# State scan of the first chunk of each sequence: paired scans over two units, with the step-size row and semaphores that support them

A Trainium2 kernel in raw Bass, reviewed for correctness before it was run.

## The reference

~~~python
import numpy as np
import jax
import jax.numpy as jnp
def _softmax(x, axis=-1):
    return jax.nn.softmax(x, axis=axis)
def _gelu(x):
    return jax.nn.gelu(x, approximate=True)
def _silu(x):
    return jax.nn.silu(x)
def _sigmoid(x):
    return jax.nn.sigmoid(x)
def _layernorm(x, axis=-1, eps=1e-05):
    m = jnp.mean(x, axis=axis, keepdims=True)
    v = jnp.var(x, axis=axis, keepdims=True)
    return (x - m) / jnp.sqrt(v + eps)
def _scatter_add(tgt, idx, src, axis=0):
    return tgt.at[idx].add(src)
def _segment_sum(src, seg, n):
    return jax.ops.segment_sum(src, seg, n)
kernel_name = 'mk_recurrent_d1_jaxref_r8_8d5eb6'
def setup_inputs(seed: int=0):
    np.random.seed(seed)
    _w = jnp.asarray
    def _L0_attn_setup():
        import jax, jax.numpy as jnp
        import numpy as np
        H = 512
        D_IN = 1024
        N = 16
        K = 4
        R = 32
        EPS = 1e-06
        def rms_forward(x, eps=EPS):
            xf = x.astype(jnp.float32)
            var = jnp.mean(xf * xf, axis=-1, keepdims=True)
            return (xf * jax.lax.rsqrt(var + eps)).astype(x.dtype)
        key = jax.random.key(seed)
        ks = jax.random.split(key, 10)
        s = 0.02
        hidden_states = jax.random.normal(ks[0], (2, 128, H), dtype=jnp.float32)
        W_in = jax.random.normal(ks[1], (2 * D_IN, H), dtype=jnp.float32) * s
        conv_w = jax.random.normal(ks[2], (D_IN, K), dtype=jnp.float32) * 0.2
        conv_b = jax.random.normal(ks[3], (D_IN,), dtype=jnp.float32) * 0.02
        W_x = jax.random.normal(ks[4], (R + 2 * N, D_IN), dtype=jnp.float32) * s
        W_dt = jax.random.normal(ks[5], (D_IN, R), dtype=jnp.float32) * s
        b_dt = jax.random.normal(ks[6], (D_IN,), dtype=jnp.float32) * 0.02
        A_log = jnp.log(jnp.broadcast_to(jnp.arange(1, N + 1, dtype=jnp.float32)[None, :], (D_IN, N)))
        D = jnp.ones((D_IN,), dtype=jnp.float32)
        W_out = jax.random.normal(ks[7], (H, D_IN), dtype=jnp.float32) * s
        return {'hidden_states': hidden_states, 'W_in': W_in, 'conv_w': conv_w, 'conv_b': conv_b, 'W_x': W_x, 'W_dt': W_dt, 'b_dt': b_dt, 'A_log': A_log, 'D': D, 'W_out': W_out}
    _L0_attn_in = _L0_attn_setup()
    def _L0_ffn_setup():
        import jax, jax.numpy as jnp
        import numpy as np
        TOP_K = 2
        key = jax.random.key(seed)
        k1, k2, k3 = jax.random.split(key, 3)
        B, S, H, O, E = (32, 1, 512, 512, 8)
        x = jax.random.normal(k1, (B, S, H), dtype=jnp.float32)
        gate_w = jax.random.normal(k2, (H, E), dtype=jnp.float32) * 0.02
        expert_w = jax.random.normal(k3, (E, H, O), dtype=jnp.float32) * 0.02
        return {'x': x, 'gate_w': gate_w, 'expert_w': expert_w}
    _L0_ffn_in = _L0_ffn_setup()
    _d = {'L0_attn_hidden_states': _L0_attn_in['hidden_states'], 'L0_attn_W_in': _L0_attn_in['W_in'], 'L0_attn_conv_w': _L0_attn_in['conv_w'], 'L0_attn_conv_b': _L0_attn_in['conv_b'], 'L0_attn_W_x': _L0_attn_in['W_x'], 'L0_attn_W_dt': _L0_attn_in['W_dt'], 'L0_attn_b_dt': _L0_attn_in['b_dt'], 'L0_attn_A_log': _L0_attn_in['A_log'], 'L0_attn_D': _L0_attn_in['D'], 'L0_attn_W_out': _L0_attn_in['W_out'], 'L0_ffn_gate_w': _L0_ffn_in['gate_w'], 'L0_ffn_expert_w': _L0_ffn_in['expert_w']}
    _x0 = _d['L0_attn_hidden_states']
    _d['L0_attn_hidden_states'] = jax.random.normal(jax.random.fold_in(jax.random.key(seed), 1), (2, 1024, 512), dtype=_x0.dtype)
    del _x0
    return _d
def reference(L0_attn_hidden_states, L0_attn_W_in, L0_attn_conv_w, L0_attn_conv_b, L0_attn_W_x, L0_attn_W_dt, L0_attn_b_dt, L0_attn_A_log, L0_attn_D, L0_attn_W_out, L0_ffn_gate_w, L0_ffn_expert_w):
    def _L0_attn_ref(hidden_states, W_in, conv_w, conv_b, W_x, W_dt, b_dt, A_log, D, W_out):
        import jax, jax.numpy as jnp
        import numpy as np
        H = 512
        D_IN = 1024
        N = 16
        K = 4
        R = 32
        EPS = 1e-06
        def rms_forward(x, eps=EPS):
            xf = x.astype(jnp.float32)
            var = jnp.mean(xf * xf, axis=-1, keepdims=True)
            return (xf * jax.lax.rsqrt(var + eps)).astype(x.dtype)
        b, L, _ = hidden_states.shape
        proj = hidden_states @ W_in.T
        x, gate = (proj[..., :D_IN], proj[..., D_IN:])
        xpad = jnp.pad(x, ((0, 0), (K - 1, 0), (0, 0)))
        xc = conv_b
        for j in range(K):
            xc = xc + conv_w[:, j] * xpad[:, j:j + L, :]
        x = jax.nn.silu(xc)
        ssm = x @ W_x.T
        ts, Bm, Cm = (ssm[..., :R], ssm[..., R:R + N], ssm[..., R + N:])
        ts = rms_forward(ts)
        Bm = rms_forward(Bm)
        Cm = rms_forward(Cm)
        dt = jax.nn.softplus(ts @ W_dt.T + b_dt)
        A = -jnp.exp(A_log.astype(jnp.float32))
        def step(state, inp):
            dt_t, B_t, C_t, u_t = inp
            dA = jnp.exp(dt_t[..., None] * A)
            state = state * dA + (dt_t * u_t)[..., None] * B_t[:, None, :]
            y = jnp.einsum('bdn,bn->bd', state, C_t)
            return (state, y)
        init = jnp.zeros((b, D_IN, N), dtype=jnp.float32)
        xs = (dt.transpose(1, 0, 2), Bm.transpose(1, 0, 2), Cm.transpose(1, 0, 2), x.transpose(1, 0, 2))
        _, ys = jax.lax.scan(step, init, xs)
        y = ys.transpose(1, 0, 2) + x * D
        y = y * jax.nn.silu(gate)
        return y @ W_out.T
    def _L0_ffn_ref(x, gate_w, expert_w):
        import jax, jax.numpy as jnp
        import numpy as np
        TOP_K = 2
        E = expert_w.shape[0]
        gate_logits = jnp.einsum('bsh,he->bse', x, gate_w)
        top_vals, top_idx = jax.lax.top_k(gate_logits, TOP_K)
        probs = jax.nn.softmax(top_vals, axis=-1)
        onehot = jax.nn.one_hot(top_idx, E, dtype=x.dtype)
        w_e = jnp.einsum('bsk,bske->bse', probs, onehot)
        expert_out = jnp.einsum('bsh,eho->bseo', x, expert_w)
        out = jnp.einsum('bseo,bse->bso', expert_out, w_e)
        return out
    x = L0_attn_hidden_states
    xn = _layernorm(x, axis=-1)
    s = _L0_attn_ref(xn, L0_attn_W_in, L0_attn_conv_w, L0_attn_conv_b, L0_attn_W_x, L0_attn_W_dt, L0_attn_b_dt, L0_attn_A_log, L0_attn_D, L0_attn_W_out)
    g = _silu(_L0_ffn_ref(xn, L0_ffn_gate_w, L0_ffn_expert_w))
    x = x + s * g
    return x
_drawn_inputs = setup_inputs
def setup_inputs(seed=0):
    import zlib
    import numpy as np
    out = dict(_drawn_inputs(seed))
    spreads = {'L0_attn_D': (1.0, 0.6)}
    factors = {'L0_attn_W_in': 5.904,
     'L0_attn_conv_w': 5.01,
     'L0_attn_conv_b': 8.0,
     'L0_attn_W_x': 5.56,
     'L0_attn_W_dt': 8.0,
     'L0_attn_b_dt': 8.0,
     'L0_attn_A_log': 8.0,
     'L0_attn_W_out': 5.007,
     'L0_ffn_gate_w': 5.901,
     'L0_ffn_expert_w': 5.058}
    for name, (base, spread) in spreads.items():
        noise = np.random.default_rng([zlib.crc32(name.encode()), seed]).standard_normal(out[name].shape)
        drawn = base * np.exp(spread * noise) if base else spread * noise
        out[name] = jnp.asarray(drawn.astype(out[name].dtype))
    for name, factor in factors.items():
        out[name] = (out[name] * factor).astype(out[name].dtype)
    return out
~~~

## The kernel before

This version passed the check below.

Parts that the change does not touch are left out, as marked.

~~~python
from contextlib import ExitStack
import concourse.bass as bass
from concourse import mybir
F32 = mybir.dt.float32
I32 = mybir.dt.int32
ALU = mybir.AluOpType
ACT = mybir.ActivationFunctionType
AX_X = mybir.AxisListType.X
P = 128
BATCH, SEQ, H = 2, 1024, 512
D_IN, N, K, R, E = 1024, 16, 4, 32, 8
TOK = BATCH * SEQ
TC = 512
NCH = TOK // TC
PER_ROW = SEQ // TC
NT = D_IN // P
HK = H // P
TT = TC // P
NG = 4
NQ = N // NG
CH = P // NG
NR = P // CH
UNITS = NR * NQ
SSM = R + 2 * N
ONES_ROW = 64
RMS_EPS, LN_EPS = 1e-6, 1e-5
LNEXP, SILU = "natural_log_exp_and_others", "silu_and_others"
TILES = NCH * NT
QUADS = NQ * TILES
RING = 4
LAST_NORMS = 12
VECTOR_TURNS = (7, 8, 9)
WARM = 26
REP = 16 * NR
RT = SEQ // P
SLOTS = 2 * RT + E - 1
ROWS = SLOTS * P
CONSTS = 2 * P + SLOTS + RT + P + BATCH * (E + 1)
FOUR_QUADS = (4, 6, 20, 22)
POOL_QUADS = {n: (0, 1, 2, 3) if n in FOUR_QUADS else (0, 1, 2) for n in range(TILES) if 2 <= n % (PER_ROW * NT) < 14}
POOL_QUADS[15], POOL_QUADS[30] = (0, 1), (0,)
SLOT_STEPS = ({2: (0, 1), 3: (2, 3), 4: (4, 5), 5: (6, 7), 6: (8, 9), 7: (10, 11), 8: (12, None), 9: (13, 14), 10: (15, 16), 11: (17, 18), 12: (19, 20), 13: (21, 22)},
              {2: (None, 0), 3: (1, 2), 4: (3, 4), 5: (5, 6), 6: (7, 8), 7: (9, 10), 8: (11, 12), 9: (13, 14), 10: (15, 16), 11: (17, 18), 12: (19, 20), 13: (21, 22)})
LATE_PUTS = [(2, 0), (2, 2), (11, 2), (12, 0), (12, 2), (13, 0), (13, 2), (13, 3)]
VECTOR_LOG = (0, 1, 2, 3, 4, 5, 7, 8, 10, 11, 12, 16, 17, 18, 19, 21, 23, 24, 26, 27, 28, 29, 31)
EARLY_X = {3: 1, 4: 3, 5: 5, 6: 7}
LATE_X = {2: 0, 3: 2, 4: 4, 5: 6}
def act_turns(k):
    return sum(j not in VECTOR_TURNS for j in range(k))
def vector_turns(k):
    return k - act_turns(k)
def pe_log(k):
    return 2 <= k < TILES and k not in VECTOR_LOG
def pe_logs(k):
    return sum(pe_log(j) for j in range(k))
def slots_at(c, t):
    return SLOT_STEPS[c // PER_ROW].get(NT * (c % PER_ROW) + t, (None, None))
# ... lines 58 to 61 left out
def pool_pairs(m):
    return sum(on_pool(k) for k in range(m))
def on_pool(m):
    return m % NQ in POOL_QUADS.get(m // NQ, ())
def dve_pairs(m):
# ... lines 67 to 71 left out
def scan_moe(nc, x, wx_in, wg_in, wdt_in, wxp, wring, gate_w, means, a_log, conv_w, conv_b, d_skip,
             token_ids, route_consts, bc_dram, rep_rows, xn_rows, xnT_rows, order, slot_rows, s_rows, out):
    with ExitStack() as ctx:
        def sb(name, *shape, dtype=F32):
            return ctx.enter_context(nc.sbuf_tensor(name, [P, *shape], dtype))
        def ps(name, *shape):
            return ctx.enter_context(nc.psum_tensor(name, [P, *shape], F32))
        def sem(name):
            return ctx.enter_context(nc.semaphore(name))
        xnT = sb("xnT", 2, HK, TC)
        w_out = sb("w_out", NT, H)
        drive = sb("drive", RING, NR, TC)
        rep = sb("rep", 2, NR, 2, TC)
        w_ring = sb("w_ring", 2, HK, H)
        w_x = sb("w_x", HK, P)
# ... lines 87 to 99 left out
        dtu = sb("dtu", 2, TC)
        dt, u = dtu[:, 0, :], dtu[:, 1, :]
        dt_in = sb("dt_in", TC)
        x_slot = sb("x_slot", 2, H)
        xT_slot = sb("xT_slot", HK, P)
        y_slot = sb("y_slot", H)
        res = sb("res", H)
        state = sb("state", NT * UNITS)
        a_neg = sb("a_neg", NT * UNITS)
        cw, cb, dsk = sb("cw", NT * K), sb("cb", NT), sb("dsk", NT)
# ... lines 110 to 142 left out
        pair_buf = [x_slot[:, 0, :], xT_slot[:, :, :].rearrange("p k m -> p (k m)"), y_slot[:, :], res[:, :]]
        sc = ps("sc_ps", NR, TC)
        y_ps, x_ps, dt_ps, f_ps = ps("y_ps", TC), ps("x_ps", TC), ps("dt_ps", TC), ps("f_ps", TC)
        pos, count = f_ps[:, 0:P], f_ps[:, P:P + BATCH * E]
        tiles, tile1 = (f_ps[:, lo:lo + BATCH * (E + 1)].rearrange("p (b e) -> p b e", e=E + 1) for lo in (160, 192))
# ... lines 148 to 152 left out
        def x_bank(j):
            return (x_ps[:, :], sc[:, 2, :], sc[:, 3, :])[j % 3] if j < NT else x_ps[:, :]
        def padded(j):
            if j >= NT or j % 3 == 0:
                return x_pad[:, :]
            return drive[:, 1 + j % 3, 0:2, :].rearrange("p r t -> p (r t)")[:, 0:TC + K - 1]
        def first_rows(c, i):
            return moe[:, i, :] if c < NCH - 1 else xy[:, 0, i, :]
        def second_rows(c, i):
            return pair_buf[i] if c < NCH - 1 else xy[:, 0, TT + i, :]
        def out_bank(c, i):
            if c < NCH - 1:
                return x_ps[:, :] if i % 2 == 0 else f_ps[:, :]
            return (x_ps[:, :], dt_ps[:, :], f_ps[:, :], sc[:, 0, :])[i]
        def gate_bank(c, t):
            return x_ps if t == NT - 1 and c < NCH - 1 else dt_ps
        def ssm_bank(c):
            return dt_ps if c == 0 else x_ps
        def mean_bank(c):
            return x_ps if c == 0 else dt_ps
        def residual(c, i):
            return w_ring[:, 1, i, :] if c < NCH - 1 else xnT[:, 0, i, :]
        def turn_bank(k):
            return (sc[:, 0, :], sc[:, 1, :], y_ps[:, :], f_ps[:, :])[k % 4]
        def turned(k):
            c, j = divmod(k, TT)
# ... lines 179 to 203 left out
        id_zero, id_ok = sem("id_zero"), sem("id_ok")
        stack_ok = sem("stack_ok")
        a_exp, a_ok = sem("a_exp"), sem("a_ok")
        dve_link, act_link = sem("dve_link"), sem("act_link")
        ln_v, ln_r = sem("ln_v"), sem("ln_r")
        xn_ok = sem("xn_ok")
        tr_mm, tr_ev, tr_dv = sem("tr_mm"), sem("tr_ev"), sem("tr_dv")
        rs_ok = sem("rs_ok")
        lgT_mm, lgT_ok, lg_mm = sem("lgT_mm"), sem("lgT_ok"), sem("lg_mm")
        lg_d, lg_e = sem("lg_d"), sem("lg_e")
        pick_ok, pos_mm = sem("pick_ok"), sem("pos_mm")
        slot_ok, prob_ok = sem("slot_ok"), sem("prob_ok")
        tok_zero = sem("tok_zero")
        s_zero, s_xn = sem("s_zero"), sem("s_xn")
        s_scat, s_list = [sem(f"s_scat{b}") for b in range(BATCH)], sem("s_list")
        s_gx = [sem(f"s_gx{s}") for s in range(2)]
        xt_mm, xt_ev = sem("xt_mm"), sem("xt_ev")
        s_ys = sem("s_ys")
        s_pair = [sem(f"s_pair{i}") for i in range(TT)]
        scaled, comb_ok, comb_last = sem("scaled"), sem("comb_ok"), sem("comb_last")
        diag_ok, skip_mm = sem("diag_ok"), sem("skip_mm")
        x_mm, x_ev = sem("x_mm"), sem("x_ev")
        pad_ok, tap_ok, halo_ok = sem("pad_ok"), sem("tap_ok"), sem("halo_ok")
        conv_ok, x_ok = sem("conv_ok"), sem("x_ok")
        g_mm, g_ok = sem("g_mm"), sem("g_ok")
        ssm_mm, sq_ok, mean_mm = sem("ssm_mm"), sem("sq_ok"), sem("mean_mm")
        ssm_r, dtin_ok = sem("ssm_r"), sem("dtin_ok")
        dt_mm = sem("dt_mm")
        abs_ok, exp_ok, ln_ok = sem("abs_ok"), sem("exp_ok"), sem("ln_ok")
        relu_ok, w_ok, log_mm = sem("relu_ok"), sem("w_ok"), sem("log_mm")
        sp_ok, dt_ok, dt_cp = sem("sp_ok"), sem("dt_ok"), sem("dt_cp")
        decay_ok, drive_ok, scan_ok = sem("decay_ok"), sem("drive_ok"), sem("scan_ok")
        state_ok = sem("state_ok")
        first_half = sem("first_half")
        low_ok, high_ok, pool_ok = sem("low_ok"), sem("high_ok"), sem("pool_ok")
        sum_ok = sem("sum_ok")
        gated = sem("gated")
        f_mm, f_ev = sem("f_mm"), sem("f_ev")
        moe_ok = sem("moe_ok")
        o_mm, o_mul, o_add = sem("o_mm"), sem("o_mul"), sem("o_add")
        kept_mul, last_add = sem("kept_mul"), sem("last_add")
        x_t = x.rearrange("(n p) h -> n p h", p=P)
        out_t = out.rearrange("(n p) h -> n p h", p=P)
        w_rows = wring.rearrange("e p k m -> (e p) k m")
        block = ctx.enter_context(nc.Block())
        def column(t, q, r):
            return t * UNITS + q * NR + r
        def low_done(eng, m):
            if on_pool(m):
                eng.wait_ge(pool_ok, pool_pairs(m + 1))
            else:
                eng.wait_ge(low_ok, dve_pairs(m + 1))
        def drives_done(eng, count):
            eng.wait_ge(drive_ok, count)
        def rep_landed(eng, k):
            for h in range(2):
                eng.wait_ge(s_rep[k % 2][h], REP // 2 * (k // 2 + 1))
        @block.sync
        def _(sp):
            for i in range(TT // 2):
                sp.dma_start(x_in[:, i, :], x_t[i]).then_inc(s_x0[i], 16)
# ... lines 265 to 312 left out
            def spread(k):
                sp.wait_ge(s_dtu, 16 * (k + 1))
                if k >= 2:
                    sp.wait_ge(decay_ok, UNITS * (k - 1))
                    drives_done(sp, NQ * (k - 1))
                for r in range(NR):
                    rows = rep_rows[k % 2, CH * r:CH * (r + 1), :].rearrange("c (o f) -> c o f", o=1)
                    sp.dma_start(rep[:, k % 2, r, :, :].rearrange("p k t -> p (k t)"),
# ... lines 321 to 430 left out
        def _(pool):
# ... lines 432 to 466 left out
            def gather_pairs(c, lo, hi):
# ... lines 468 to 475 left out
                for i in range(lo, hi):
# ... lines 477 to 479 left out
                    for dst, row in ((first_rows(c, i), row1), (second_rows(c, i), row2)):
                        pool.indirect_dma_start(dst, None, slot_rows[b][:, :],
                                                bass.IndirectOffsetOnAxis(ap=row[:, k:k + 1], axis=0)).then_inc(s_pair[i], 16)
            def drives(m):
                n, q = divmod(m, NQ)
                if n >= TILES:
                    return
                c, t = divmod(n, NT)
                if m >= RING:
                    pool.wait_ge(sum_ok, m - RING + 1)
                if q == 0:
                    rep_landed(pool, n)
                if t == 0:
                    pool.wait_ge(s_b[q], 16 * (c + 1))
                pool.tensor_tensor(drive[:, m % RING, :, :], rep[:, n % 2, :, 1, :],
                                   b_all[:, q:q + 1, :].broadcast_to([P, NR, TC]), ALU.mult).then_inc(drive_ok, 1)
            def low_products(m):
                n, q = divmod(m, NQ)
                if not on_pool(m):
                    return
                c, t = divmod(n, NT)
                pool.wait_ge(scan_ok, NR * m + 2)
                if c % PER_ROW < PER_ROW - 1:
                    pool.wait_ge(state_ok, kept_states(m) + 1)
                if t == 0:
                    pool.wait_ge(s_c[q], 16 * (c + 1))
                pool.tensor_tensor(drive[:, m % RING, 0:2, :], drive[:, m % RING, 0:2, :],
                                   c_all[:, q:q + 1, :].broadcast_to([P, 2, TC]), ALU.mult).then_inc(pool_ok, 1)
            def combine(c, lo, hi):
                for k in range(TT * c + lo, TT * c + hi):
                    i = k - TT * c
                    pool.wait_ge(scaled, 2 * (k + 1))
                    pool.tensor_tensor(moe[:, i, :], moe[:, i, :], pair_buf[i], ALU.add).then_inc(comb_ok, 1)
            def multiply_kept(c, lo, hi):
                b = c // PER_ROW
                pool.wait_ge(s_s, 16 * (b + 1))
                for i in range(lo, hi):
                    pool.wait_ge(moe_ok, TT * c + i + 1)
                    pool.tensor_tensor(moe[:, i, :], w_ring[:, 0, i, :], moe[:, i, :], ALU.mult).then_inc(kept_mul, 1)
            def add_residual(c, i):
                b = c // PER_ROW
# ... lines 521 to 524 left out
                pool.wait_ge(s_res[c], 16)
                pool.tensor_tensor(moe[:, i, :], moe[:, i, :], residual(c, i), ALU.add).then_inc(o_add, 1)
            pool.wait_ge(rs_ok, 1)
            pool.wait_ge(xn_ok, TT)
            for k in range(TT, LAST_NORMS):
                pool.tensor_scalar(x_in[:, k, :], x_in[:, k, :], mv[:, k, 0:1], nr[:, k:k + 1],
                                   ALU.subtract, ALU.mult).then_inc(xn_ok, 1)
            pool.wait_ge(conv_ok, NT)
            pool.wait_ge(pick_ok, 1)
            pool.wait_ge(s_b[0], 16)
            for h in range(2):
                pool.wait_ge(s_rep[0][h], REP // 2)
                pool.tensor_tensor(drive[:, 0, 2 * h:2 * h + 2, :], rep[:, 0, 2 * h:2 * h + 2, 1, :],
                                   b_all[:, 0:1, :].broadcast_to([P, 2, TC]), ALU.mult).then_inc(drive_ok if h else first_half, 1)
            drives(1)
            for n in range(TILES):
# ... lines 541 to 583 left out
                if c and even and t == 2:
                    add_residual(c - 1, 3)
                drives(NQ * n + 5)
                if not chunk_end:
                    low_products(NQ * n + 3)
# ... lines 589 to 598 left out
        def _(act):
# ... lines 600 to 607 left out
            def copy_transposed(tiles):
                for k in tiles:
                    act.wait_ge(tr_mm, k + 1)
                    act.copy(*turned(k)).then_inc(tr_ev, 1)
            def copy_x(j):
                c, t = divmod(j, NT)
# ... lines 614 to 619 left out
                act.wait_ge(x_mm, j + 1)
                act.copy(padded(j)[:, K - 1:], x_bank(j)).then_inc(x_ev, 1)
                act.wait_ge(pad_ok, j + 1)
                act.wait_ge(x_ev, j + 1)
# ... lines 624 to 644 left out
            for t in range(4, NT):
                copy_x(t)
                silu_x(t - 2)
            silu_x(NT - 2)
            copy_transposed(range(TT, 6))
            silu_x(NT - 1)
            copy_transposed(range(6, 7))
            def exponent(k):
                act.wait_ge(dt_mm, k + 1)
                if k:
                    act.wait_ge(dt_ok, k)
                act.activation(t_e[:, :], dt_ps[:, :], ACT.Abs).then_inc(abs_ok, 1)
                act.wait_ge(abs_ok, k + 1)
                act.activation(t_e[:, :], t_e[:, :], ACT.Exp, scale=-1.0).then_inc(exp_ok, 1)
                if pe_log(k):
                    act.activation(dt_ps[:, :], dt_ps[:, :], ACT.Relu).then_inc(relu_ok, 1)
            def logarithm(k):
                act.wait_ge(exp_ok, k + 1)
                act.activation(t_w[:, :], t_e[:, :], ACT.Identity, bias=1.0).then_inc(w_ok, 1)
                act.activation(t_l[:, :], t_e[:, :], ACT.Ln, bias=1.0).then_inc(ln_ok, 1)
                if pe_log(k):
                    act.wait_ge(w_ok, k + 1 + pe_logs(k))
                    act.activation(t_w[:, :], t_w[:, :], ACT.Identity, scale=-1.0, bias=1.0).then_inc(w_ok, 1)
            def softplus(k):
                exponent(k)
                logarithm(k)
            def keep_dt(k):
                act.wait_ge(dt_ok, k + 1)
                if k:
                    act.wait_ge(s_dtu, 16 * k)
                act.copy(dt, dt_ps[:, :]).then_inc(dt_cp, 1)
            def keep_states(m, h):
                n, q = divmod(m, NQ)
                c, t = divmod(n, NT)
                if c % PER_ROW == PER_ROW - 1:
                    return
                lo = column(t, q, 2 * h)
                if h == 0 and on_pool(m):
                    last = drive[:, m % RING, 0:2, TC - 1]
                else:
                    last = sc[:, 2 * h:2 * h + 2, TC - 1]
                act.activation(state[:, lo:lo + 2], last, ACT.Copy).then_inc(state_ok, 1)
            def decays(m, h):
                n, q = divmod(m, NQ)
                if n >= TILES:
                    return
                t = n % NT
                if m:
                    if h:
                        act.wait_ge(high_ok, m)
                    elif on_pool(m - 1):
                        act.wait_ge(scan_ok, NR * (m - 1) + 2)
                    else:
                        act.wait_ge(low_ok, dve_pairs(m))
                    keep_states(m - 1, h)
                    if (m - 1) // (NQ * NT) % PER_ROW < PER_ROW - 1:
                        act.wait_ge(state_ok, kept_states(m - 1) + h + 1)
                if q == 0:
                    act.wait_ge(s_rep[n % 2][h], REP // 2 * (n // 2 + 1))
                for r in (2 * h, 2 * h + 1):
                    lo = column(t, q, r)
                    act.activation(sc[:, r, :], rep[:, n % 2, r, 0, :], ACT.Exp,
                                   scale=a_neg[:, lo:lo + 1]).then_inc(decay_ok, 1)
            def copy_slot_T(b, j):
                if j is None:
# ... lines 710 to 714 left out
                if b and j == 0:
                    act.wait_ge(comb_ok, TT * (PER_ROW * b - 1) + 2)
                act.copy(xT_slot[:, :, :], f_ps[:, :].rearrange("p (k t) -> p k t", k=HK)).then_inc(xt_ev, 1)
            def copy_slot_y(b, j):
                if j is None:
                    return
                m = SLOTS * b + j
                act.wait_ge(f_mm, m + 1)
                if m:
                    act.wait_ge(s_ys, 16 * m)
                if b and j == 0:
                    act.wait_ge(comb_ok, TT * (PER_ROW * b - 1) + 3)
                act.copy(y_slot[:, :], f_ps[:, :]).then_inc(f_ev, 1)
            def store_slot(b, j):
                if j is None:
                    return
                m = SLOTS * b + j
                act.wait_ge(f_ev, m + 1)
                act.dma_start(slot_rows[b][P * j:P * (j + 1), :], y_slot[:, :]).then_inc(s_ys, 16)
            def copy_out(c, i):
                act.wait_ge(o_mm, TT * c + i + 1)
                if c:
                    act.wait_ge(s_out[i], 16 * c)
                act.copy(moe[:, i, :], x_ps[:, :]).then_inc(s_ev, 1)
            def store_out(c, i):
                b = c // PER_ROW
                act.wait_ge(s_ev, TT * b + i + 1)
                act.dma_start(s_rows[b][P * i:P * (i + 1), :], moe[:, i, :]).then_inc(s_keep, 16)
            def keep_rows(k):
                act.wait_ge(dt_cp, k + 1)
                act.wait_ge(dt_ok, k + 1)
                if k >= 2:
                    rep_landed(act, k - 2)
                act.dma_start(rep_rows[k % 2], dtu[:, :, :].rearrange("p k t -> p (k t)")).then_inc(s_dtu, 16)
            def diagonal(n):
                if n:
                    act.wait_ge(skip_mm, n)
                act.activation(diag[:, :], ident[:, :], ACT.Copy, scale=dsk[:, n % NT:n % NT + 1]).then_inc(diag_ok, 1)
            def silu_gate(n):
                c, t = divmod(n, NT)
                act.wait_ge(g_mm, n + 1)
                if n:
                    act.wait_ge(gated, n)
                act.activation(gate[:, :], gate_bank(c, t)[:, :], ACT.Silu).then_inc(g_ok, 1)
            def scale_pairs(c, lo, hi):
                if c == 0 and lo == 0:
                    act.wait_ge(prob_ok, 1)
                for i in range(lo, hi):
                    k = TT * c + i
                    act.wait_ge(s_pair[i], 16 * 2 * (c + 1))
                    for rows, prob in ((first_rows(c, i), p1), (second_rows(c, i), p2)):
                        act.activation(rows, rows, ACT.Copy, scale=prob[:, k:k + 1]).then_inc(scaled, 1)
            def silu_moe(c, lo, hi):
                if c < NCH - 1:
                    act.wait_ge(comb_ok, TT * c + hi)
                    rows = moe[:, lo:hi, :]
                else:
                    act.wait_ge(comb_last, hi)
                    rows = xy[:, 0, lo:hi, :]
                act.activation(rows, rows, ACT.Silu).then_inc(moe_ok, hi - lo)
            def rms(c):
                act.wait_ge(ssm_mm, c + 1)
                if c:
                    act.wait_ge(dt_ok, NT * c)
                act.activation(t_e[0:SSM, :], ssm_bank(c)[0:SSM, :], ACT.Square).then_inc(sq_ok, 1)
            def rms_root(c):
# ... lines 781 to 788 left out
            act.wait_ge(lgT_mm, 1)
            act.copy(logit_T[:, :], f_ps[:, :]).then_inc(lgT_ok, 1)
            keep_dt(0)
            keep_rows(0)
# ... lines 793 to 872 left out
        def _(dve):
# ... lines 874 to 895 left out
            def variances(lo, hi):
# ... lines 897 to 900 left out
                dve.wait_ge(dve_link, links[0])
                dve.tensor_scalar(nv[:, lo:hi], mv[:, lo:hi, 1], LN_EPS, None, ALU.add).then_inc(ln_v, 1)
            def normalise(tiles):
                for k in tiles:
                    dve.tensor_scalar(x_in[:, k, :], x_in[:, k, :], mv[:, k, 0:1], nr[:, k:k + 1],
                                      ALU.subtract, ALU.mult).then_inc(xn_ok, 1)
            def roots(count, lo, hi):
                dve.wait_ge(ln_r, count)
# ... lines 909 to 917 left out
            def route_ranks():
# ... lines 919 to 935 left out
                link(dve.tensor_scalar(both.rearrange(by_expert, e=E, j=RT), ranks, 2.0, None, ALU.is_le))
                link(dve.tensor_tensor_scan(so_far, goes_on, both, 0.0, ALU.mult, ALU.add))
                dve.sem_inc(pick_ok, 1)
                link(dve.tensor_scalar(first.rearrange(by_expert, e=E, j=RT), ranks, 1.0, None, ALU.is_le))
# ... lines 940 to 943 left out
            def route_rows():
                dve.wait_ge(pos_mm, 1)
                link(dve.memset(tiles[:, :, 0:1], 0.0))
                link(dve.tensor_tensor(over, count.rearrange("p (g o) -> p g o", o=1).broadcast_to([P, BATCH * E, RT]),
                                       steps.rearrange("p (o j) -> p o j", o=1).broadcast_to([P, BATCH * E, RT]), ALU.is_gt))
                link(dve.tensor_reduce(tiles[:, :, 1:], over.rearrange("p (b e) j -> p b e j", e=E), AX_X, ALU.add))
                for to in (tile0, tile1):
                    dve.tensor_tensor_scan(to.rearrange("p b e -> p (b e)"), row_on, tiles.rearrange("p b e -> p (b e)"), 0.0,
                                           ALU.mult, ALU.add).then_inc(dve_link, 1)
                    links[0] += 1
                dve.wait_ge(dve_link, links[0])
                for b in range(BATCH):
                    part = pos.rearrange("p (b e j) -> p b e j", e=E, j=RT)[:, b, :, :]
                    link(dve.tensor_tensor(row_of.rearrange("p (b e j) -> p b e j", e=E, j=RT)[:, b, :, :], part,
                                           tile0[:, b, 0:E].rearrange("p (e o) -> p e o", o=1).broadcast_to([P, E, RT]), ALU.add))
                    dve.tensor_tensor(past[:, b, :, :], tile1[:, b:b + 1, 1:E].broadcast_to([P, SLOTS, E - 1]),
                                      slot_no.rearrange("p (j o) -> p j o", o=1).broadcast_to([P, SLOTS, E - 1]),
                                      ALU.is_le).then_inc(dve_link, 1)
                    links[0] += 1
                dve.wait_ge(dve_link, links[0])
                link(dve.tensor_tensor(sel, picks, row_of.rearrange("p (o s) -> p o s", o=1).broadcast_to([P, 2, P]), ALU.mult))
                dve.tensor_reduce(row_ps.rearrange("p (g j) -> p g j", j=RT), sel.rearrange("p k (b e j) -> p (k b) j e", b=BATCH, j=RT), AX_X, ALU.add).then_inc(dve_link, 1)
                dve.tensor_reduce(e_no, past.rearrange("p b j e -> p (b j) e"), AX_X, ALU.add).then_inc(dve_link, 1)
                links[0] += 2
                dve.wait_ge(dve_link, links[0])
                dve.tensor_scalar(rows[:, :], row_ps, float(P), None, ALU.mult).then_inc(dve_link, 1)
                dve.tensor_scalar(e_row[:, :], e_no, float(P), None, ALU.mult).then_inc(dve_link, 1)
                links[0] += 2
                dve.wait_ge(dve_link, links[0])
                dve.sem_inc(slot_ok, 1)
            def route_weights():
                dve.wait_ge(lg_e, 1)
                link(dve.tensor_tensor(sel, picks, weight.rearrange("p (o s) -> p o s", o=1).broadcast_to([P, 2, P]), ALU.mult))
                link(dve.tensor_reduce(e_both.rearrange("p k (b j) -> p (k b) j", j=RT), sel.rearrange("p k (b e j) -> p (k b) j e", b=BATCH, j=RT),
                                       AX_X, ALU.add))
                link(dve.tensor_reduce(r1, e_both.rearrange("p k t -> p t k"), AX_X, ALU.add))
                link(dve.reciprocal(r1, r1))
                link(dve.tensor_tensor(p1[:, :], e1, r1, ALU.mult))
                dve.tensor_tensor(p2[:, :], e2, r1, ALU.mult).then_inc(prob_ok, 1)
            def convolve(j):
                c, t = divmod(j, NT)
# ... lines 985 to 990 left out
                for k in range(1, K):
                    tap = dve.scalar_tensor_tensor(out=x_bank(j) if k < K - 1 else xy[:, c % 2, t, :], in0=padded(j)[:, k:k + TC],
                                                   scalar=cw[:, t * K + k:t * K + k + 1], in1=x_bank(j),
                                                   op0=ALU.mult, op1=ALU.add)
                    if k < K - 1:
                        link(tap)
                    else:
                        tap.then_inc(conv_ok, 1)
            spreads(1)
            dve.wait_ge(a_exp, 1)
            dve.tensor_scalar(a_neg[:, :], a_neg[:, :], -1.0, None, ALU.mult).then_inc(a_ok, 1)
            convolve(0)
            spreads(2)
            convolve(1)
            spreads(3)
            variances(TT, NCH * TT)
            convolve(2)
            roots(2, TT, NCH * TT)
            dve.sem_inc(rs_ok, 1)
            for t in range(3, NT):
                convolve(t)
            dve.wait_ge(xn_ok, LAST_NORMS)
            normalise(range(LAST_NORMS, NCH * TT))
            for k in VECTOR_TURNS:
                dve.wait_ge(tr_mm, k + 1)
                dve.tensor_copy(*turned(k)).then_inc(tr_dv, 1)
            def times_x(k):
                c, t = divmod(k, NT)
                if pe_log(k):
                    dve.wait_ge(log_mm, pe_logs(k + 1))
                else:
                    dve.wait_ge(sp_ok, k + 1 - pe_logs(k))
                dve.wait_ge(x_ok, k + 1)
                if k:
                    dve.wait_ge(s_dtu, 16 * k)
                dve.tensor_tensor(u, dt_ps[:, :], xy[:, c % 2, t, :], ALU.mult).then_inc(dt_ok, 1)
            def step_sizes(k):
                dve.wait_ge(ln_ok, k + 1)
                link(dve.scalar_tensor_tensor(out=dt_ps[:, :], in0=dt_ps[:, :], scalar=0.0, in1=t_e[:, :],
                                              op0=ALU.max, op1=ALU.add))
                link(dve.scalar_tensor_tensor(out=dt_ps[:, :], in0=t_w[:, :], scalar=-1.0, in1=dt_ps[:, :],
                                              op0=ALU.add, op1=ALU.subtract))
                dve.tensor_tensor(dt_ps[:, :], t_l[:, :], dt_ps[:, :], ALU.subtract).then_inc(sp_ok, 1)
                times_x(k)
            def scans(m, h):
                n, q = divmod(m, NQ)
                c, t = divmod(n, NT)
                if m == 0 and h == 0:
                    dve.wait_ge(first_half, 1)
                elif m == 0 or h == 0:
                    drives_done(dve, m + 1)
                follows = c % PER_ROW > 0
                if follows:
                    dve.wait_ge(state_ok, kept_states(m - NQ * NT) + h + 1)
                for r in (2 * h, 2 * h + 1):
                    lo = column(t, q, r)
                    to = drive[:, m % RING, r, :] if h == 0 and on_pool(m) else sc[:, r, :]
                    dve.wait_ge(decay_ok, NR * m + r + 1)
                    dve.tensor_tensor_scan(to, sc[:, r, :], drive[:, m % RING, r, :],
                                           state[:, lo:lo + 1] if follows else 0.0,
                                           ALU.mult, ALU.add).then_inc(scan_ok, 1)
            def products(m, h):
                n, q = divmod(m, NQ)
                c, t = divmod(n, NT)
                dve.wait_ge(scan_ok, NR * m + 2 * h + 2)
                if t == 0:
                    dve.wait_ge(s_c[q], 16 * (c + 1))
                dve.tensor_tensor(drive[:, m % RING, 2 * h:2 * h + 2, :], sc[:, 2 * h:2 * h + 2, :],
                                  c_all[:, q:q + 1, :].broadcast_to([P, 2, TC]),
                                  ALU.mult).then_inc(high_ok if h else low_ok, 1)
            def low(m):
                scans(m, 0)
                if not on_pool(m):
                    products(m, 0)
            def high(m):
                scans(m, 1)
                products(m, 1)
            def gate_tile(n):
                c, t = divmod(n, NT)
                dve.wait_ge(sum_ok, NQ * (n + 1))
                dve.wait_ge(g_ok, n + 1)
                dve.tensor_tensor(xy[:, c % 2, t, :], y_ps[:, :], gate[:, :], ALU.mult).then_inc(gated, 1)
            def combine_last(lo, hi):
                c = NCH - 1
                for i in range(lo, hi):
                    k = TT * c + i
                    dve.wait_ge(scaled, 2 * (k + 1))
                    dve.tensor_tensor(first_rows(c, i), first_rows(c, i), second_rows(c, i), ALU.add).then_inc(comb_last, 1)
            def out_tile(c, i):
                k = TT * c + i
                dve.wait_ge(o_mm, k + 1)
                dve.wait_ge(moe_ok, k + 1)
                dve.tensor_tensor(first_rows(c, i), out_bank(c, i), first_rows(c, i), ALU.mult).then_inc(o_mul, 1)
            def add_residual_last(i):
                c = NCH - 1
                dve.wait_ge(o_mul, TT * (c // PER_ROW) + i + 1)
                dve.wait_ge(s_res[c], 16)
                dve.tensor_tensor(first_rows(c, i), first_rows(c, i), residual(c, i), ALU.add).then_inc(last_add, 1)
            def rms(c):
                dve.wait_ge(ssm_r, c + 1)
                r, mean, tmp = t_w[0:SSM, :], mean_bank(c)[0:SSM, :], t_l[0:SSM, :]
                link(dve.scalar_tensor_tensor(out=mean, in0=mean, scalar=RMS_EPS, in1=r, op0=ALU.add, op1=ALU.mult))
                link(dve.tensor_tensor(mean, mean, r, ALU.mult))
                link(dve.scalar_tensor_tensor(out=tmp, in0=mean, scalar=-3.0, in1=r, op0=ALU.add, op1=ALU.mult))
                if c:
                    dve.wait_ge(s_bc0, 16 * c)
                    dve.wait_ge(dt_mm, NT * c)
                dve.scalar_tensor_tensor(out=dt_in[0:SSM, :], in0=tmp, scalar=-0.5, in1=ssm_bank(c)[0:SSM, :],
                                         op0=ALU.mult, op1=ALU.mult).then_inc(dtin_ok, 1)
            rms(0)
            step_sizes(0)
# ... lines 1102 to 1157 left out
        def _(pe):
# ... lines 1159 to 1215 left out
            def step_sizes(k):
# ... lines 1217 to 1219 left out
                if k:
                    pe.wait_ge(dt_ok, k)
                    pe.wait_ge(dt_cp, k)
                if k >= 2:
                    pe.wait_ge(g_ok, k - 1)
                pe.wait_ge(s_wdt, 16)
                pe.matmul(dt_ps[:, :], w_dt[:, t, :], dt_in[:, :], start=True, stop=True).then_inc(dt_mm, 1)
            def add_log(k):
                if not pe_log(k):
# ... lines 1229 to 1233 left out
                pe.matmul(dt_ps[:, :], ident[:, :], t_w[:, :], start=False, stop=False, skip_group_check=True)
                pe.matmul(dt_ps[:, :], ident[:, :], t_l[:, :], start=False, stop=True, skip_group_check=True).then_inc(log_mm, 1)
            def gate_in(n):
                c, t = divmod(n, NT)
# ... lines 1238 to 1242 left out
                else:
                    pe.wait_ge(dt_ok, min(n + 2, TILES))
                    pe.wait_ge(dt_cp, min(n + 2, TILES))
                for h in range(HK):
                    mm = pe.matmul(gate_bank(c, t)[:, :], w_g[:, h, :], xnT[:, c % 2, h, :],
# ... lines 1248 to 1261 left out
            def expert(b, j):
# ... lines 1263 to 1271 left out
                last.then_inc(f_mm, 1)
            def skip(n):
                c, t = divmod(n, NT)
                pe.wait_ge(diag_ok, n + 1)
# ... lines 1276 to 1415 left out
def kernel(**inputs):
# ... lines 1417 to 1458 left out
    aps = [nc.dram_tensor(k, a.shape, I32 if a.dtype == np.int32 else F32, kind="ExternalInput").ap()
           for k, a in arrays.items()]
    bc = nc.dram_tensor("bc_rows", (NCH, 2 * N, TC), F32, kind="Internal").ap()
    rep_rows = nc.dram_tensor("rep_rows", (2, P, 2 * TC), F32, kind="Internal").ap()
    xn_rows = nc.dram_tensor("xn_rows", (TOK, H), F32, kind="Internal").ap()
    xnT_rows = nc.dram_tensor("xnT_rows", (NCH - 2, P, HK, TC), F32, kind="Internal").ap()
    order = [nc.dram_tensor(f"order{b}", (ROWS, 1), I32, kind="Internal").ap() for b in range(BATCH)]
    slot_rows = [nc.dram_tensor(f"slot_rows{b}", (ROWS, H), F32, kind="Internal").ap() for b in range(BATCH)]
    s_rows = [nc.dram_tensor(f"s_rows{b}", (TC, H), F32, kind="Internal").ap() for b in range(BATCH)]
    out = nc.dram_tensor("out", (TOK, H), F32, kind="ExternalOutput").ap()
# ... lines 1469 to 1472 left out
~~~

## The change

In the first chunk of each sequence the scan state starts from zero, so two 512-step scans that share a half can run as one 1024-step vector instruction. To stop the first unit's state from leaking into the second, the decay at step 0 is forced to zero. Column 0 of the stored step sizes is set once per sequence to a very large `RESET`, so `exp(a * dt)` vanishes there, while `u` still uses the true step size from PSUM. Later chunks keep the separate scans seeded from `state`, and the vector engine issues fewer instructions.

~~~diff
--- before.py
+++ after.py
@@ -23,8 +23,9 @@
 UNITS = NR * NQ
 SSM = R + 2 * N
 ONES_ROW = 64
 RMS_EPS, LN_EPS = 1e-6, 1e-5
+RESET = 1e34
 LNEXP, SILU = "natural_log_exp_and_others", "silu_and_others"
 TILES = NCH * NT
 QUADS = NQ * TILES
 RING = 4
@@ -230,9 +231,9 @@
         ssm_r, dtin_ok = sem("ssm_r"), sem("dtin_ok")
         dt_mm = sem("dt_mm")
         abs_ok, exp_ok, ln_ok = sem("abs_ok"), sem("exp_ok"), sem("ln_ok")
         relu_ok, w_ok, log_mm = sem("relu_ok"), sem("w_ok"), sem("log_mm")
-        sp_ok, dt_ok, dt_cp = sem("sp_ok"), sem("dt_ok"), sem("dt_cp")
+        sp_ok, dt_ok, dt_cp, reset_ok = sem("sp_ok"), sem("dt_ok"), sem("dt_cp"), sem("reset_ok")
         decay_ok, drive_ok, scan_ok = sem("decay_ok"), sem("drive_ok"), sem("scan_ok")
         state_ok = sem("state_ok")
         first_half = sem("first_half")
         low_ok, high_ok, pool_ok = sem("low_ok"), sem("high_ok"), sem("pool_ok")
@@ -671,9 +672,10 @@
             def keep_dt(k):
                 act.wait_ge(dt_ok, k + 1)
                 if k:
                     act.wait_ge(s_dtu, 16 * k)
-                act.copy(dt, dt_ps[:, :]).then_inc(dt_cp, 1)
+                skip = 0 if k // NT % PER_ROW else 1
+                act.copy(dt[:, skip:], dt_ps[:, skip:]).then_inc(dt_cp, 1)
             def keep_states(m, h):
                 n, q = divmod(m, NQ)
                 c, t = divmod(n, NT)
                 if c % PER_ROW == PER_ROW - 1:
@@ -742,8 +744,9 @@
                 act.dma_start(s_rows[b][P * i:P * (i + 1), :], moe[:, i, :]).then_inc(s_keep, 16)
             def keep_rows(k):
                 act.wait_ge(dt_cp, k + 1)
                 act.wait_ge(dt_ok, k + 1)
+                act.wait_ge(reset_ok, k // (PER_ROW * NT) + 1)
                 if k >= 2:
                     rep_landed(act, k - 2)
                 act.dma_start(rep_rows[k % 2], dtu[:, :, :].rearrange("p k t -> p (k t)")).then_inc(s_dtu, 16)
             def diagonal(n):
@@ -1022,8 +1025,10 @@
                     dve.wait_ge(sp_ok, k + 1 - pe_logs(k))
                 dve.wait_ge(x_ok, k + 1)
                 if k:
                     dve.wait_ge(s_dtu, 16 * k)
+                if t == 0 and c % PER_ROW == 0:
+                    dve.memset(dt[:, 0:1], RESET).then_inc(reset_ok, 1)
                 dve.tensor_tensor(u, dt_ps[:, :], xy[:, c % 2, t, :], ALU.mult).then_inc(dt_ok, 1)
             def step_sizes(k):
                 dve.wait_ge(ln_ok, k + 1)
                 link(dve.scalar_tensor_tensor(out=dt_ps[:, :], in0=dt_ps[:, :], scalar=0.0, in1=t_e[:, :],
@@ -1041,14 +1046,21 @@
                     drives_done(dve, m + 1)
                 follows = c % PER_ROW > 0
                 if follows:
                     dve.wait_ge(state_ok, kept_states(m - NQ * NT) + h + 1)
+                if not follows:
+                    pair = sc[:, 2 * h:2 * h + 2, :].rearrange("p r t -> p (r t)")
+                    drives = drive[:, m % RING, 2 * h:2 * h + 2, :].rearrange("p r t -> p (r t)")
+                    dve.wait_ge(decay_ok, NR * m + 2 * h + 2)
+                    dve.tensor_tensor_scan(drives if h == 0 and on_pool(m) else pair, pair, drives, 0.0,
+                                           ALU.mult, ALU.add).then_inc(scan_ok, 2)
+                    return
                 for r in (2 * h, 2 * h + 1):
                     lo = column(t, q, r)
                     to = drive[:, m % RING, r, :] if h == 0 and on_pool(m) else sc[:, r, :]
                     dve.wait_ge(decay_ok, NR * m + r + 1)
                     dve.tensor_tensor_scan(to, sc[:, r, :], drive[:, m % RING, r, :],
-                                           state[:, lo:lo + 1] if follows else 0.0,
+                                           state[:, lo:lo + 1],
                                            ALU.mult, ALU.add).then_inc(scan_ok, 1)
             def products(m, h):
                 n, q = divmod(m, NQ)
                 c, t = divmod(n, NT)
~~~

## The check

The check is the build for the chip, then a run in the instruction-level simulator with its race detector on. The run must end, and the outputs must be finite and agree with the reference within bounds. The ways it can end:

A. it passes
B. a data race: two accesses to the same memory (SBUF, PSUM or DRAM) that nothing orders, a PSUM bank conflict among them
C. a semaphore race: a wait that different increments can meet, or an increment or clear that is not ordered with a wait and can change what the wait sees
D. deadlock or hang: instructions wait on each other for ever, whether the build finds the cycle, the simulator stops, or the run times out
E. NaN or inf turns up in an output or on the way
F. wrong values: finite, but they differ from the reference by more than the check allows
G. a read of memory that was never written or still holds another tile's data, or an access out of bounds
H. the build refuses the kernel: no space, an operand or instruction that the hardware rules do not allow, or a check of the builder such as low-precision accumulation
I. the chip stops the program with an error

## The review, before the run

**Column 0 of `dt` (least trusted).**
- There are now two writers. The vector engine runs `dve.memset(dt[:, 0:1], RESET)`, and ScalarE runs `act.copy(dt[:, skip:], dt_ps[:, skip:])`.
- The memset runs at k = 0 and k = 16. `skip` is 1 for k = 0..7 and 16..23, and 0 for k = 8..15 and 24..31. One memset therefore survives all eight tiles of its chunk, and the next chunk writes real values over it.
- At k = 16 the memset follows `dve.wait_ge(s_dtu, 16 * k)`, a count of 256. All sixteen earlier stores have then read `dtu`. Store 15 was itself issued after `dt_cp >= 16`, so copy 15 is ordered before the memset.
- At k = 8 the full copy waits for `s_dtu` 128, so stores 0..7 have finished reading `RESET`.
- `keep_rows` waits for `reset_ok` at `k // 16 + 1`, which is 1 and then 2. There are exactly two increments. Each comes before the `dt_ok` increment of its own tile, so the new wait closes no cycle.
- Column 0 is never stored unwritten.

**Who reads the altered value.** Among the lines shown, `rep[..., 0, :]` feeds only the `Exp` in `decays`. The drives read `rep[..., 1, :]`, which is `u`, computed from `dt_ps` with the true step. The step-0 input is unchanged.

**Numerics of the reset.**
- `A_log` is 8·log n, so |A| runs from 1 to 16^8 = 4.3e9.
- For n = 1..3 the product is finite, at most about 6.6e37 in size. From n = 4 on, 1e34 · 65536 passes the fp32 maximum and becomes −inf inside the activation.
- The Trainium skill's page on ScalarE activation LUTs gives exp(−inf) = 0 after the affine. The stored decay is therefore 0 for every n.
- No product is 0·inf, because `a_neg` is nonzero and the state before the boundary is finite. At the boundary the scan gives state·0 + drive, which is the drive exactly. At the first element it gives 0·0 + drive.
- The −inf is never written to memory. A simulator that objects to the internal overflow is the remaining risk.

**Merged scan operands.** `pair` and `drives` are both [128, 1024] and contiguous. One input is in PSUM and one in SBUF. The output overwrites one of them element for element, as before. It spans two PSUM banks; `products` already reads two banks in one instruction, and the skill's advanced-details page allows multi-bank reads.

**PSUM banks.**
- The scan waits for `decay_ok` at `NR * m + 2 * h + 2`, so both ScalarE writes to its banks are finished.
- ScalarE's next write to banks 0 and 1 waits for `low_ok`, or for `scan_ok` at `NR * (m - 1) + 2`. Its write to banks 2 and 3 waits for `high_ok`.
- Bank 2h is entered later than before. A consumer waiting for an odd `scan_ok` value would only be held longer. No new overlap appears.

**Counts.**
- `scan_ok` gains 2 per half, 4 per quad, as before. The waits shown are all at even boundaries.
- An increment above 1 on a compute instruction already exists: `then_inc(moe_ok, hi - lo)`.
- The two decays of a half are issued with no wait between them, so requiring both cannot deadlock.

**Drive input.** For m = 0, h = 0, `first_half` covers units 0 and 1. For h = 1, `drives_done(dve, 1)` covers units 2 and 3. For later quads the h = 0 wait covers all four units.

**State hand-over.** `keep_states` still reads column `TC - 1` of each unit, which holds that unit's own final state. On pool quads, for h = 0, it reads `drive`, where the merged scan wrote. The Pool product waits for `scan_ok` at `NR * m + 2` and for `state_ok`.

**Builder.** One semaphore is added to the list. The local name `drives` in `scans` and `skip` in `keep_dt` do not disturb the functions of those names on other engines. The slices `dt[:, 1:]` and `dt_ps[:, 1:]` start on 4-byte boundaries. The unconditional `state[:, lo:lo + 1]` is reached only when `follows` holds.

A 0.86, B 0.03, C 0.01, D 0.02, E 0.03, F 0.02, G 0.01, H 0.02, I 0.00

Forecast: A.

## The result

The version produced NaN or inf.

~~~text
NonfiniteError: dt.float32@rep_set:[[8192, 128], [1, 512]]_scaled_and_biased has 96 nonfinite elements, 0.146484375%
~~~

## The repair

A later version passed the same check. Against the failing version:

~~~diff
--- before.py
+++ after.py
@@ -18,19 +18,19 @@
 TT = TC // P
 NG = 4
 NQ = N // NG
 CH = P // NG
 NR = P // CH
 UNITS = NR * NQ
 SSM = R + 2 * N
 ONES_ROW = 64
 RMS_EPS, LN_EPS = 1e-6, 1e-5
-RESET = 1e34
+RESET = 1e27
 LNEXP, SILU = "natural_log_exp_and_others", "silu_and_others"
 TILES = NCH * NT
 QUADS = NQ * TILES
 RING = 4
 LAST_NORMS = 12
 VECTOR_TURNS = (7, 8, 9)
 WARM = 26
 REP = 16 * NR
 RT = SEQ // P
~~~

## Why

**The fault.** The fault is the size of `RESET = 1e34`, which `dve.memset(dt[:, 0:1], RESET)` writes into column 0 of the step sizes. That column reaches `rep[:, n % 2, r, 0, :]` through `rep_rows`. ScalarE then runs `act.activation(sc[:, r, :], rep[:, n % 2, r, 0, :], ACT.Exp, scale=a_neg[:, lo:lo + 1])`. The scaling comes before the exponential, and there the product overflows fp32.

**The arithmetic.** `A_log` is drawn as log n for n = 1..16 and multiplied by 8, so `a_neg` holds −n^8, from −1 to −4.29e9. The fp32 maximum is about 3.4e38.
- n = 1: 1e34. n = 2: 2.6e36. n = 3: 6.6e37. All three are finite.
- n = 4: 65536 · 1e34 = 6.6e38, which overflows. So does every larger n, up to 4.3e43 at n = 16.

**The message.** The tensor is named `dt.float32@rep_set`, with pattern `[[8192, 128], [1, 512]]`. A row of `rep` has 2 · NR · 2 · TC = 2 · 4 · 2 · 512 = 8192 elements, so this is the [128, 512] input of that `Exp`. The suffix `_scaled_and_biased` places the bad values after the multiply and before the function.

The count is 96 of 65536, or 0.146484375%. Only column 0 holds `RESET`, so 96 of the 128 partitions overflow there, which is three of the four groups of 32 (`CH` is 32, `NG` is 4). That fits a layout in which one instruction covers values of n four apart. For `q` = 0 these are 1, 5, 9 and 13, and the last three overflow. With four consecutive n in one instruction the count could only be 32 or 128.

The lines that lay out `a_log` are left out, so the layout is inferred from the count. Under it `q` = 0, 1 and 2 all give 96 and `q` = 3 gives 128. The message does not say which of these raised it. In code order `q` = 0 comes first within a tile.

**The repair.** One line changes: `RESET = 1e27`. The largest product is now 1e27 · 4.29e9 = 4.3e36, about 79 times below the fp32 maximum. The smallest is 1e27, and exp(−1e27) is still 0 in fp32. The decay at step 0 therefore keeps the value the merged scan needs, and the overflow is gone. By the same arithmetic 1e28 would also fit and 1e29 would not (not run).

This is a cure at the source: the infinite intermediate no longer exists. It probably does not change the result, since exp(−inf) and exp(−1e27) are both 0. What the failing version would have output is not run.

**What has nothing to do with it.** The merged scan over `pair` and `drives`, the `reset_ok` semaphore, the `skip` slice in `keep_dt` and the increment of 2 on `scan_ok` are all unchanged in the version that passed.

## On a chip

Probably only the checker objects: the Trainium skill's page on ScalarE activation LUTs gives 0 for exp of −Inf after the affine, as measured, so the stored decay would be the intended 0. That the failing kernel gives right outputs on a chip is not run.

## The review in hindsight

The review found the exact place and the arithmetic: "From n = 4 on, 1e34 · 65536 passes the fp32 maximum and becomes −inf inside the activation." It even wrote "A simulator that objects to the internal overflow is the remaining risk." Yet it gave E 0.03 and forecast A.

The sentence "The −inf is never written to memory." is right as far as the printed code shows. What went wrong is the weight put on it: the review gave a test of values that are not stored almost no share, and let the chip's answer for exp(−inf) all but close the question. Case E covers a NaN or inf that turns up "in an output or on the way", and an infinite scaled input is one on the way. Once the review had shown that the scaled column 0 overflows for every n from 4 on, the infinity was certain and only the checker's reach was open. That called for a large share on E.

The remaining findings, on the two writers of column 0, the `scan_ok` counts and the PSUM order, agree with the later version that passed with those lines unchanged.

## What to carry to other kernels

When a large constant is used to force an exponential to zero, multiply it by the largest scale it will meet and compare the product with the fp32 maximum, then by the smallest scale to see that the result is still zero. Pick a value that satisfies both ends. A harmless final value does not clear an infinite intermediate: this check tests the scaled input of an activation before the function is applied. If an infinity is proved on the way, treat it as a failure of such a check even where the chip's function maps it to 0.
